# A change to a kernel

A Trainium2 kernel in raw Bass. Each change is traced through the code before it is run; then its result is given, and at the end why.

## The inputs

The reference program's inputs, by name, type and shape:

~~~text
x: float32 [1024, 512]
src: int32 [17408]
dst: int32 [17408]
L0_gnn_W_rel1: float32 [512, 512]
L0_gnn_b_rel1: float32 [512]
L0_gnn_W_root1: float32 [512, 512]
L0_gnn_W_lin1: float32 [512, 512]
L0_gnn_b_lin1: float32 [512]
L0_gnn_W_rel2: float32 [512, 512]
L0_gnn_b_rel2: float32 [512]
L0_gnn_W_root2: float32 [512, 512]
L0_gnn_W_lin2: float32 [512, 512]
L0_gnn_b_lin2: float32 [512]
L0_mix_ln1_s: float32 [2, 512]
L0_mix_ln1_b: float32 [2, 512]
L0_mix_Wq: float32 [2, 512, 512]
L0_mix_bq: float32 [2, 512]
L0_mix_Wk: float32 [2, 512, 512]
L0_mix_bk: float32 [2, 512]
L0_mix_Wv: float32 [2, 512, 512]
L0_mix_bv: float32 [2, 512]
L0_mix_Wo: float32 [2, 512, 512]
L0_mix_bo: float32 [2, 512]
L0_mix_proj: float32 [2, 256, 64]
L0_mix_ln2_s: float32 [2, 512]
L0_mix_ln2_b: float32 [2, 512]
L0_mix_W1: float32 [2, 512, 2048]
L0_mix_b1: float32 [2, 2048]
L0_mix_W2: float32 [2, 2048, 512]
L0_mix_b2: float32 [2, 512]
L0_ffn_router_w: float32 [512, 8]
L0_ffn_w1: float32 [8, 512, 32]
L0_ffn_b1: float32 [8, 32]
L0_ffn_w2: float32 [8, 32, 512]
L0_ffn_b2: float32 [8, 512]
L0_ffn_gamma: float32 [8, 512]
L0_ffn_beta: float32 [8, 512]
~~~

## The kernel

This version passes the check below. Parts that the changes do not touch are left out, as marked.

~~~python
import concourse.bass as bass
from concourse import mybir
from contextlib import ExitStack
N, D, P = 1024, 512, 128
NT, KT = N // P, D // P
H = 2
NH, DH, M = 8, 64, 256
MT = M // P
E_TOT = 2 * 8192 + 1024
EC = E_TOT // P
EP = EC // 2
EXP, EF = 8, 32
FC = 4
LAYERS = 2
EPS_LN, EPS_MOE, EPS_K = 1e-5, 1e-6, 1e-4
DN = float(DH) ** -0.25
SLOTS, PIECES = 4, 2
MIX_SLOTS = 4 + 2 * FC
GNN_SLOTS = 4
N_SLOTS = LAYERS * MIX_SLOTS + LAYERS * GNN_SLOTS
BANKS = 4
f32, f32r = mybir.dt.float32, mybir.dt.float32r
bf16, f16, i32, u32 = mybir.dt.bfloat16, mybir.dt.float16, mybir.dt.int32, mybir.dt.uint32
RMAX = bass.bass_isa.ReduceOp.max
ALU, ACT, AX = mybir.AluOpType, mybir.ActivationFunctionType, mybir.AxisListType
def numbered(names):
    return {name: i for i, name in enumerate(names)}
STEPS = NH // 2 * (NT // 2)
MIX_A = numbered(
    [("n1", h, k) for h in range(H) for k in range(KT)]
    + [("q", m, h) for m in range(KT) for h in range(H)]
    + [("k", m, h) for m in range(KT) for h in range(H)]
    + [("ddq", g, j) for g in range(STEPS) for j in range(2)]
    + [("o", h, k) for h in range(H) for k in range(KT)]
    + [("n2", h, k) for h in range(H) for k in range(KT)]
    + [("f", c, m, h) for c in range(FC) for m in range(KT) for h in range(H)]
)
def attention_order():
    for g in range(STEPS + 2):
        pair, s = divmod(g, NT // 2)
        if s == 0 and g < STEPS:
            yield "ctx", pair
            if pair + 1 < NH // 2:
                yield "ddk", pair + 1
        if g < STEPS:
            yield "ddq", g
        if 1 <= g <= STEPS:
            yield "tr", g - 1
        if g >= 2:
            yield "at", g - 2
def ring_v_attention():
    for what, g in attention_order():
        if what == "ddk":
            yield from (("ddk", g, s, j) for s in range(NT // 2) for j in range(2))
        elif what != "ddq":
            yield from ((what, g, j) for j in range(2))
FFN_ORDER = [("f", 0), ("f", 1), ("g", 0), ("f", 2), ("g", 1), ("f", 3), ("g", 2), ("g", 3)]
MIX_V = numbered(
    [("diag", w, m, h) for w in range(2) for m in range(KT) for h in range(H)]
    + [("ddk", 0, s, j) for s in range(NT // 2) for j in range(2)]
    + [("v", t) for t in range(NT)]
    + list(ring_v_attention())
# ... lines 63 to 65 left out
NA, NV = len(MIX_A), len(MIX_V)
assert NA % BANKS == 0 and NV % BANKS == 0
MIX_SPLIT = numbered([n for n in MIX_A if n[0] in ("n1", "o", "n2", "f")])
NS = len(MIX_SPLIT)
MIX_W = numbered(["q", "k", "v", "o"] + [w for w in FFN_ORDER])
GNN_A = numbered([(w, h, m) for w in ("g", "l") for h in range(H) for m in range(KT)])
GNN_V = numbered([("p", t) for t in range(NT)])
def build(nc, x, ends_c, wstream, cols, rows, projt, gcols, b1col, small, w2, ident_c, headmask_c,
          repl_c, iota_c, pair_c, iota8_c, out):
    ctx = ExitStack()
    with ctx:
        sem = lambda name: ctx.enter_context(nc.semaphore(name))
        sb = lambda name, shape, dt=f32: ctx.enter_context(nc.sbuf_tensor(name, shape, dt))
# ... lines 79 to 87 left out
        ndiag = sb("ndiag", [P, 2, NT, NH])
        stats = sb("stats", [P, NT, 6])
        mv = sb("mv", [P, 2 * NT, 2])
        vare = sb("vare", [P, 2 * NT])
        rstd = sb("rstd", [P, 2 * NT])
# ... lines 93 to 109 left out
        KB = 1024
# ... lines 111 to 117 left out
        at = lambda name, shape, dt, region, skip=0: nc.alloc_sbuf_tensor_at(name, shape, dt, offset=offs[region] + skip)
# ... lines 119 to 121 left out
        Xm = at("xm", [P, NT, D], f32, "xm")
        hT = at("ht_hi", [P, KT, N], f32r, "ht"), at("ht_lo", [P, KT, N], f32r, "ht", 16 * KB)
        qT = at("q_t", [P, KT, N], f32, "q")
        kT = at("k_t", [P, KT, N], f32, "k")
        V = at("v_sb", [P, NT, NH // 2, 2 * (DH + 1)], f32, "v")
        nat = at("nat", [P, NT, D], f32, "nat")
        sq = at("sq", [P, 2, 512], f32, "nat")
        expk = at("expk", [P, 2, NT, M], f32, "nat")
        work = at("work", [P, 4, 512], f32, "work")
        rows_sb = at("rows_sb", [P, 3, D], f32, "rows")
        fT = [(at("f0_hi", [P, KT, N], f32r, "q"), at("f0_lo", [P, KT, N], f32r, "k")),
              (at("f1_hi", [P, KT, N], f32r, "v"), at("f1_lo", [P, KT, N], f32r, "v", 16 * KB))]
# ... lines 134 to 154 left out
        zz = [at(f"z{k}", [P, NT, D], f32, "ht", 16 * KB * k) for k in range(2)]
# ... lines 156 to 164 left out
        psA = ctx.enter_context(nc.psum_tensor("ps_a", [P, BANKS, 512], f32))
        psV = ctx.enter_context(nc.psum_tensor("ps_v", [P, BANKS, 512], f32))
        a_full, a_empty = sem("a_full"), sem("a_empty")
        v_full, v_empty = sem("v_full"), sem("v_empty")
# ... lines 169 to 173 left out
        sq_ready = sem("sq_ready")
        normed = sem("normed")
        var_ready, eps_added, rstd_ready = sem("var_ready"), sem("eps_added"), sem("rstd_ready")
# ... lines 177 to 179 left out
        bias_added = sem("bias_added")
# ... lines 181 to 192 left out
        stats_done, x_normed, nkall_done = sem("stats_done"), sem("x_normed"), sem("nkall_done")
        qmax_done, rden_done, ends_done = sem("qmax_done"), sem("rden_done"), sem("ends_done")
        A_BASE, V_BASE, S_BASE = LAYERS * NA, LAYERS * NV, LAYERS * NS
        GA_T = A_BASE
        GA = GA_T + H * KT
        MA_T = GA + LAYERS * 16
        MA_H = MA_T + H * KT
        GV = V_BASE
        GV_X = GV + LAYERS * NT
        MV_L = GV_X + NT
        MV_O = MV_L + 1
        MV_R = MV_O + 6
        MV_Z = MV_R + 8
        MV_G = MV_Z + 2 * NT
        SP_T = S_BASE
        SP_G = SP_T + H * KT
        SP_M = SP_G + LAYERS * 16
        NORM_X, NORM_MIX = 0, 2 * NT
        NORM_G = LAYERS * NORM_MIX
        NORM_M = NORM_G + NT
        LN_MIX, LN_G, LN_M, LN_Y = 2, 2 + 4 * LAYERS, 4 + 4 * LAYERS, 6 + 4 * LAYERS
        W_GNN = LAYERS * MIX_SLOTS
        def free(i):
            return i + 1
        def done(i):
            return i + (1 + BANKS)
        def hold(engine):
            engine.sem_inc(held, 1)
        def nodes(t):
            return slice(t * P, (t + 1) * P)
        def half(h):
            return slice(h * 512, (h + 1) * 512)
        def pair_bounds(engine, g):
            load = lambda n, least, most: engine.value_load(bound_i[0:1, n, bass.ds(g, 1)], min_val=least, max_val=most)
            return load(0, 0, EP - 1), load(1, 1, EP), load(4, 0, (NT + 1) * EP)
        block = ctx.enter_context(nc.Block())
        @block.sync
        def _(sp):
            sp.dma_start(ident[:], ident_c).then_inc(consts_in, 16)
            sp.dma_start(headmask[:], headmask_c).then_inc(consts_in, 16)
            sp.dma_start(gcol_sb[:], gcols).then_inc(consts_in, 16)
            sp.dma_start(b1_sb[:], b1col).then_inc(consts_in, 16)
            sp.dma_start(iota8[:], iota8_c).then_inc(consts_in, 16)
            sp.dma_start(repl[:], repl_c).then_inc(consts_in, 16)
            for j in range(PIECES):
                sp.dma_start(stage[:, j, :], wstream[0, j]).then_inc(w_in[j], 16)
            with sp.Fori(1, N_SLOTS) as s:
                for j in range(PIECES):
                    sp.wait_ge(w_split, s * PIECES + (j - 1))
                    sp.dma_start(stage[:, j, :], wstream[s, j]).then_inc(w_in[j], 16)
            for t in range(NT):
                sp.wait_ge(v_empty, done(MV_G + 2 * NT + t))
                sp.dma_start(out[t * P:(t + 1) * P, :], Xm[:, t, :]).then_inc(stored, 16)
            sp.wait_ge(stored, 16 * NT)
        @block.tensor
        def _(pe):
# ... lines 249 to 252 left out
            def part(tensors, k, columns):
                return tensors[0][:, k, columns], tensors[1][:, k, columns]
            def weight(slot, k, columns=slice(0, 512)):
                return Whi[:, slot, k, columns], Wlo[:, slot, k, columns]
            def bank_a(i, base=0):
                pe.wait_ge(a_empty, base + free(i))
                return psA[:, i % BANKS, :]
            def bank_v(i, base=0):
                pe.wait_ge(v_empty, base + free(i))
                return psV[:, i % BANKS, :]
            def turn(ps, sources, full):
                for n, source in enumerate(sources):
                    last = nc.tensor.transpose(ps[:, nodes(n)], source, ident[:])
                last.then_inc(full, 1)
            def into_t(w, right, m, h, ps):
                for k in range(KT):
                    last = mm3(ps, w(k, nodes(m)), part(right, k, half(h)), k == 0, k == KT - 1)
                return last
            def into_nat(w, left, t, ps):
                for k in range(KT):
                    last = mm3(ps, part(left, k, nodes(t)), w(k), k == 0, k == KT - 1)
                return last
            def slot_of(n):
                return lambda k, columns=slice(0, 512): weight(n, k, columns)
            pe.wait_ge(consts_in, 96)
            def mix_layer(L):
                a0, v0, s0 = L * NA, L * NV, L * NS
                def bank(ring, name):
                    return bank_a(MIX_A[name], a0) if ring == "a" else bank_v(MIX_V[name], v0)
                def written_a(name):
                    pe.wait_ge(a_empty, a0 + done(MIX_A[name]))
                def written_v(name):
                    pe.wait_ge(v_empty, v0 + done(MIX_V[name]))
                def weight_slot(name):
                    pe.wait_ge(w_split, L * (MIX_SLOTS * PIECES) + (MIX_W[name] + 1) * PIECES)
                    return slot_of(MIX_W[name] % SLOTS)
                def need_split(name):
                    pe.wait_ge(split, s0 + done(MIX_SPLIT[name]))
                def turn_normed(which):
                    for h in range(H):
                        pe.wait_ge(normed, L * NORM_MIX + (NT * (which - 1) + 4 * (h + 1)))
                        for k in range(KT):
                            turn(bank("a", (f"n{which}", h, k)), [nat[:, 4 * h + n, nodes(k)] for n in range(4)], a_full)
                turn_normed(1)
                def diag(w, m, h):
                    i = w * 8 + m * H + h
                    ps = bank("v", ("diag", w, m, h))
                    pe.wait_ge(sq_ready, L * 16 + (i + 1))
                    for n in range(4):
                        last = nc.tensor.matmul(ps[:, 2 * n:2 * n + 2], sq[:, i % 2, nodes(n)], headmask[:],
                                                start=True, stop=True)
                    last.then_inc(v_full, 1)
                behind = None
                for w, name in enumerate(("q", "k")):
                    slot = weight_slot(name)
                    for m in range(KT):
                        for h in range(H):
                            need_split(("n1", h, KT - 1))
                            into_t(slot, hT, m, h, bank("a", (name, m, h))).then_inc(a_full, 1)
                            if behind:
                                diag(*behind)
                            behind = w, m, h
                diag(*behind)
                pe.wait_ge(par_in, L * 32 + 32)
                def scores(source, pair, s, banks, full):
                    for n in range(2):
                        for j in range(2):
                            head = slice(DH * j, DH * (j + 1))
                            last = nc.tensor.matmul(banks[j][:, M * n:M * (n + 1)],
                                                    source[head, pair, nodes(2 * s + n)], proj_sb[head, :],
                                                    start=True, stop=True)
                            if n == 1:
                                last.then_inc(full, 1)
                def ddk(pair):
                    for s in range(NT // 2):
                        scores(kT, pair, s, [bank("v", ("ddk", pair, s, j)) for j in range(2)], v_full)
# ... lines 329 to 369 left out
                for t in range(NT):
                    need_split(("o", t // 4, KT - 1))
                    into_nat(slot, hT, t, bank("v", ("wo", t))).then_inc(v_full, 1)
                turn_normed(2)
                for kind, c in FFN_ORDER:
                    slot = weight_slot((kind, c))
                    if kind == "f":
                        for m in range(KT):
                            for h in range(H):
                                need_split(("n2", h, KT - 1))
                                into_t(slot, hT, m, h, bank("a", ("f", c, m, h))).then_inc(a_full, 1)
                    else:
                        need_split(("f", c, KT - 1, H - 1))
                        for t in range(NT):
                            into_nat(slot, fT[c % 2], t, bank("v", ("g", c, t))).then_inc(v_full, 1)
            with pe.Fori(0, LAYERS) as L:
                mix_layer(L)
            for h in range(H):
                pe.wait_ge(normed, NORM_G + 4 * (h + 1))
                for k in range(KT):
                    turn(bank_a(GA_T + h * KT + k), [xg[:, 4 * h + n, nodes(k)] for n in range(4)], a_full)
# ... lines 391 to 495 left out
        def _(act):
# ... lines 497 to 499 left out
            def evacuate(i, n, base_a, base_s, func, own_wait=False, **how):
                act.wait_ge(a_full, base_a + (i + 1))
                act.wait_ge(split, base_s + free(n))
                if own_wait:
                    hold(act)
                nc.scalar.activation(work[:, n % 4, :], psA[:, i % BANKS, :], func, **how).then_inc(a_empty, 1)
            def mix_layer(L):
                a0, s0, v0 = L * NA, L * NS, L * NV
                act.wait_ge(a_empty, a0 + BANKS)
                act.wait_ge(bias_added, L * 2 * NT + 1)
                act.wait_ge(v_empty, v0 + 1)
                act.dma_start(col_sb[:], cols[L]).then_inc(par_in, 16)
                act.dma_start(proj_sb[:], projt[L]).then_inc(par_in, 16)
                act.dma_start(rows_sb[:], rows[L].partition_broadcast(P)).then_inc(rows_in, 16)
                act.wait_ge(par_in, L * 32 + 32)
                def out(name, func, **how):
                    evacuate(MIX_A[name], MIX_SPLIT[name], a0, s0, func, **how)
                def column(n):
                    return col_sb[:, n:n + 1]
                for h in range(H):
                    for k in range(KT):
                        out(("n1", h, k), ACT.Identity, scale=column(k), bias=column(4 + k))
                for w, (name, dest) in enumerate((("q", qT), ("k", kT))):
                    for m in range(KT):
                        for h in range(H):
                            i, n = MIX_A[(name, m, h)], w * 8 + m * H + h
                            bias = column(8 + 4 * w + m)
                            act.wait_ge(a_full, a0 + (i + 1))
                            if n >= 2:
                                w2_, r = divmod(n - 2, 8)
                                act.wait_ge(v_full, v0 + (MIX_V[("diag", w2_, r // 2, r % 2)] + 1))
                            nc.scalar.activation(sq[:, n % 2, :], psA[:, i % BANKS, :], ACT.Square,
                                                 bias=bias).then_inc(sq_ready, 1)
                            nc.scalar.activation(dest[:, m, half(h)], psA[:, i % BANKS, :],
                                                 ACT.Identity, bias=bias).then_inc(a_empty, 1)
                def exp_k(pair, first, last):
                    act.wait_ge(kbias_ready, L * (NH // 2) + (pair + 1))
                    for n in range(first, last):
                        j, t = divmod(n, NT)
                        nc.scalar.activation(expk[:, j, t, :], expk[:, j, t, :], ACT.Exp, scale=DN,
                                             bias=kbias[:, pair, j, t:t + 1]).then_inc(expk_done, 1)
                exp_k(0, 0, 2 * NT)
                for g in range(STEPS):
                    pair, s = divmod(g, NT // 2)
                    for j in range(2):
                        i = MIX_A[("ddq", g, j)]
                        act.wait_ge(qbias_ready, L * 2 * STEPS + (2 * g + j + 1))
                        if g:
                            act.wait_ge(v_full, v0 + (MIX_V[("tr", g - 1, j)] + 1))
                        for n in range(2):
                            last = nc.scalar.activation(work[:, j, M * n:M * (n + 1)],
                                                        psA[:, i % BANKS, M * n:M * (n + 1)], ACT.Exp, scale=DN,
                                                        bias=qbias[:, g, j, n:n + 1])
                        last.then_inc(a_empty, 1)
                    if s and pair + 1 < NH // 2:
                        exp_k(pair + 1, (0, 6, 11)[s - 1], (6, 11, 16)[s - 1])
                for h in range(H):
                    for k in range(KT):
                        out(("o", h, k), ACT.Copy)
                for h in range(H):
                    for k in range(KT):
                        out(("n2", h, k), ACT.Identity, scale=column(16 + k), bias=column(20 + k))
                for c in range(FC):
                    for m in range(KT):
                        for h in range(H):
                            out(("f", c, m, h), ACT.Gelu_apprx_tanh, bias=column(24 + 4 * c + m))
            with act.Fori(0, LAYERS) as L:
                mix_layer(L)
            def gbias(L, n):
                return gcol_sb[:, bass.ds(L * 8 + n, 1)]
            act.wait_ge(v_empty, done(V_BASE - 1))
            act.wait_ge(bias_added, LAYERS * 2 * NT + 1)
            for t in range(NT):
                act.dma_start(nat[:, t, :], x[t * P:(t + 1) * P, :]).then_inc(x_in, 16)
            act.dma_start(ends_i[:], ends_c).then_inc(ends_in, 16)
            act.dma_start(iota[:], iota_c.partition_broadcast(P)).then_inc(ends_in, 16)
# ... lines 576 to 588 left out
            for m in range(2):
                for h in range(H):
                    i = MA_H + 2 * m + h
                    act.wait_ge(a_full, i + 1)
                    nc.scalar.activation(h1[:, m, half(h)], psA[:, i % BANKS, :], ACT.Relu,
                                         bias=b1_sb[:, m:m + 1]).then_inc(a_empty, 1)
            act.wait_ge(gate_in, 1)
            nc.scalar.activation(gate[:, 1, :], gate[:, 0, :], ACT.Exp).then_inc(gate_exp, 1)
        @block.gpsimd
        def _(pool):
            pool.sem_inc(bias_added, 1)
            nc.gpsimd.memset(nhalf[:], -0.5).then_inc(p_chain, 1)
            pool.wait_ge(p_chain, 1)
            def split_weight(s, slot):
                for j in range(PIECES):
                    whole = slice(2 * j, 2 * j + 2)
                    hi, lo = (w[:, slot, whole, :].rearrange("p a b -> p (a b)") for w in (Whi, Wlo))
                    pool.wait_ge(w_in[j], s * 16 + 16)
                    hold(pool)
                    nc.gpsimd.tensor_copy(hi, stage[:, j, :]).then_inc(w_high, 1)
                    pool.wait_ge(w_high, s * PIECES + (j + 1))
                    nc.gpsimd.tensor_tensor(lo, stage[:, j, :], hi.bitcast(f32), ALU.subtract).then_inc(w_split, 1)
            def inverse_deviation(base, n, columns, eps=EPS_LN):
                pool.wait_ge(var_ready, base + (n + 1))
                hold(pool)
                nc.gpsimd.tensor_scalar(vare[:, columns], mv[:, columns, 1], eps, None, ALU.add).then_inc(eps_added, 1)
                pool.wait_ge(eps_added, base + (n + 1))
                nc.gpsimd.tensor_tensor(rstd[:, columns], vare[:, columns], nhalf[:, columns], ALU.pow).then_inc(rstd_ready, 1)
            def both_halves(base, n, eps=EPS_LN):
                for h in range(H):
                    inverse_deviation(base, n + h, slice(4 * h, 4 * h + 4), eps)
            split_weight(0, 0)
            both_halves(0, 0)
            for n in range(1, 4):
                split_weight(n, n)
            def mix_layer(L):
                a0, v0 = L * NA, L * NV
                w_base = L * MIX_SLOTS
                def load(n, last_user):
                    ring, name = last_user
                    if ring == "a":
                        pool.wait_ge(a_full, a0 + (MIX_A[name] + 1))
                    else:
                        pool.wait_ge(v_full, v0 + (MIX_V[name] + 1))
                    split_weight(w_base + n, n % SLOTS)
                def add_row(r, ready):
                    pool.wait_ge(rows_in, L * 16 + 16)
                    pool.wait_ge(normed, L * NORM_MIX + ready)
                    for t in range(NT):
                        nc.gpsimd.tensor_tensor(Xm[:, t, :], Xm[:, t, :], rows_sb[:, r, :], ALU.add).then_inc(bias_added, 1)
                both_halves(L * 4, LN_MIX)
                add_row(1, NT)
                for pair in range(NH // 2):
                    pool.wait_ge(kmax_ready, L * (NH // 2) + (pair + 1))
                    hold(pool)
                    nc.gpsimd.partition_all_reduce(kall[:, pair, :], kmax1[:, pair, :], P, RMAX).then_inc(kall_ready, 1)
                    for j in range(2):
                        pool.wait_ge(expk_done, L * NH * NT + (2 * pair + j + 1) * NT)
                        hold(pool)
                        e = expk[:, j, :, :].rearrange("p t m -> p (t m)")
                        nc.gpsimd.tensor_scalar(e, e, EPS_K, None, ALU.add).then_inc(expk_eps, 1)
                    if pair < 3:
                        load(4 + pair, (("a", ("q", KT - 1, H - 1)), ("a", ("k", KT - 1, H - 1)), ("v", ("v", NT - 1)))[pair])
                both_halves(L * 4, LN_MIX + 2)
                add_row(2, 2 * NT)
                load(7, ("v", ("wo", NT - 1)))
                for n in range(8, 16):
                    kind, c = FFN_ORDER[n - 8]
                    load(n, ("a", ("f", c, KT - 1, H - 1)) if kind == "f" else ("v", ("g", c, NT - 1)))
            with pool.Fori(0, LAYERS) as L:
                mix_layer(L)
            both_halves(0, LN_G)
            for t in range(NT):
                pool.wait_ge(normed, NORM_G + NT)
                nc.gpsimd.tensor_tensor(Xm[:, t, :], Xm[:, t, :], nat[:, t, :], ALU.add).then_inc(bias_added, 1)
            pool.wait_ge(span_ready, 1)
            nc.gpsimd.partition_all_reduce(span[:].rearrange("p a b -> p (a b)"), span_p[:].rearrange("p a b -> p (a b)"),
# ... lines 666 to 671 left out
            split_weight(W_GNN + 5, 1)
            pool.wait_ge(a_full, GA + 16)
            split_weight(W_GNN + 6, 2)
            split_weight(W_GNN + 7, 3)
# ... lines 676 to 679 left out
        def _(dve):
            dve.sem_inc(v_empty, BANKS)
            dve.sem_inc(split, BANKS)
            def statistics(source, columns):
                for t in columns:
                    last = nc.vector.bn_stats(stats[:, t % NT, :], source(t))
                last.then_inc(stats_done, 1)
            def aggregate(columns, count):
                dve.wait_ge(stats_done, count)
                hold(dve)
                for t in columns:
                    last = nc.vector.bn_aggr(mv[:, t, :], stats[:, t % NT, :])
                last.then_inc(var_ready, 1)
            def normalise(source, dest, sem_, base=0, n=0):
                for h in range(H):
                    tiles = range(4 * h, 4 * h + 4)
                    statistics(source, tiles)
                    aggregate(tiles, base + (n + h + 1))
                for h in range(H):
                    dve.wait_ge(rstd_ready, base + (n + h + 1))
                    for t in range(4 * h, 4 * h + 4):
                        last = nc.vector.tensor_scalar(dest[:, t, :], source(t), mv[:, t, 0:1], rstd[:, t:t + 1],
                                                       ALU.subtract, ALU.mult)
                        if sem_ is not None:
                            last.then_inc(sem_, 1)
                return last
            def split_block(n, base, hi, lo, after=None):
                dve.wait_ge(a_empty, after)
                nc.vector.tensor_copy(hi, work[:, n % 4, :]).then_inc(high, 1)
                dve.wait_ge(high, base + (n + 1))
                nc.vector.tensor_tensor(lo, work[:, n % 4, :], hi.bitcast(f32), ALU.subtract).then_inc(split, 1)
            dve.wait_ge(x_in, 16 * NT)
            normalise(lambda t: nat[:, t, :], Xm, None).then_inc(x_normed, 1)
            dve.wait_ge(x_normed, 1)
            def mix_layer(L):
                a0, v0, s0 = L * NA, L * NV, L * NS
                def job(*name):
                    i = MIX_V[name]
                    dve.wait_ge(v_full, v0 + (i + 1))
                    return psV[:, i % BANKS, :]
                def split_t(name, tensors, k, h):
                    split_block(MIX_SPLIT[name], s0, tensors[0][:, k, half(h)], tensors[1][:, k, half(h)],
                                after=a0 + done(MIX_A[name]))
                dve.wait_ge(v_empty, v0 + BANKS)
                normalise(lambda t: Xm[:, t, :], nat, normed, L * 4, LN_MIX)
                for h in range(H):
                    for k in range(KT):
                        split_t(("n1", h, k), hT, k, h)
                for w in range(2):
                    for m in range(KT):
                        for h in range(H):
                            ps = job("diag", w, m, h)
                            nc.vector.tensor_scalar(ndiag[:, w, 4 * h:4 * h + 4, 2 * m:2 * m + 2],
                                                    ps[:, 0:8].rearrange("p (t j) -> p t j", j=2), -0.5 * DN * DN, None,
                                                    ALU.mult).then_inc(v_empty, 1)
                def ddk(pair):
                    for s in range(NT // 2):
                        for j in range(2):
                            ps = job("ddk", pair, s, j)
                            nc.vector.tensor_scalar(expk[:, j, 2 * s:2 * s + 2, :],
                                                    ps.rearrange("p (t m) -> p t m", m=M), 1.0, -3.0e38, ALU.mult, ALU.max,
                                                    accum_out=kmax[:, pair, j, s:s + 1]).then_inc(v_empty, 1)
                    dve.wait_ge(v_empty, v0 + done(MIX_V[("ddk", pair, NT // 2 - 1, 1)]))
                    nc.vector.tensor_reduce(kmax1[:, pair, :], kmax[:, pair, :, :], axis=AX.X,
                                            op=ALU.max).then_inc(kmax_ready, 1)
# ... lines 745 to 760 left out
                for what, g in attention_order():
# ... lines 762 to 765 left out
                    for j in range(2):
# ... lines 767 to 784 left out
                        else:
# ... lines 786 to 788 left out
                            nc.vector.tensor_tensor(V[:, 2 * s:2 * s + 2, pair, 1 + DH * j:1 + DH * (j + 1)], ps[:, :, 1 - j:1 - j + DH],
                                                    rden[:, g, j, :].unsqueeze(2).to_broadcast([P, 2, DH]),
                                                    ALU.mult).then_inc(v_empty, 1)
                    if what == "ddq" and s == 0 and pair + 1 < NH // 2:
                        k_bias(pair + 1)
                for h in range(H):
                    for k in range(KT):
                        split_t(("o", h, k), hT, k, h)
                def onto_residual(name, t):
                    ps = job(*name)
                    nc.vector.tensor_tensor(Xm[:, t, :], ps, Xm[:, t, :], ALU.add).then_inc(v_empty, 1)
                dve.wait_ge(bias_added, L * 2 * NT + (NT + 1))
                for t in range(NT):
                    onto_residual(("wo", t), t)
                dve.wait_ge(v_empty, v0 + done(MIX_V[("wo", NT - 1)]))
                normalise(lambda t: Xm[:, t, :], nat, normed, L * 4, LN_MIX + 2)
                for h in range(H):
                    for k in range(KT):
                        split_t(("n2", h, k), hT, k, h)
                dve.wait_ge(bias_added, L * 2 * NT + (2 * NT + 1))
                for kind, c in FFN_ORDER:
                    if kind == "f":
                        for m in range(KT):
                            for h in range(H):
                                split_t(("f", c, m, h), fT[c % 2], m, h)
                    else:
                        if c:
                            dve.wait_ge(v_empty, v0 + done(MIX_V[("g", c - 1, NT - 1)]))
                        for t in range(NT):
                            onto_residual(("g", c, t), t)
            with dve.Fori(0, LAYERS) as L:
                mix_layer(L)
            dve.wait_ge(x_in, 2 * 16 * NT)
            dve.wait_ge(v_empty, done(V_BASE - 1))
            normalise(lambda t: nat[:, t, :], xg, normed, 0, LN_G)
            for n in range(H * KT):
                h, k = divmod(n, KT)
                split_block(SP_T + n, 0, hT[0][:, k, half(h)], hT[1][:, k, half(h)], after=done(GA_T + n))
# ... lines 827 to 939 left out
            for q in range(2):
                for m in range(2):
                    for h in range(H):
                        i = MV_R + 4 * q + 2 * m + h
                        dve.wait_ge(v_full, i + 1)
                        nc.vector.tensor_tensor(hm[q][:, m, half(h)], psV[:, i % BANKS, :], h1[:, m, half(h)],
                                                ALU.mult).then_inc(v_empty, 1)
            for q in range(2):
                for t in range(NT):
                    i = MV_Z + q * NT + t
                    dve.wait_ge(v_full, i + 1)
                    nc.vector.tensor_tensor(zz[q][:, t, :], psV[:, i % BANKS, :], Xf[:, t, :], ALU.add).then_inc(v_empty, 1)
                dve.wait_ge(v_empty, done(MV_Z + q * NT + NT - 1))
                columns = range(q * NT, (q + 1) * NT)
                statistics(lambda c: zz[q][:, c - q * NT, :], columns)
                aggregate(columns, LN_Y + q + 1)
            for q in range(2):
                dve.wait_ge(rstd_ready, LN_Y + q + 1)
                then(nc.vector.tensor_tensor(gscale[:, q, :], rstd[:, q * NT:(q + 1) * NT], gate[:, 2 + q, :], ALU.mult))
                for t in range(NT):
# ... lines 960 to 962 left out
                    dve.wait_ge(v_full, i + 1)
                    nc.vector.tensor_tensor(ut[:, u, :], psV[:, i % BANKS, :], ut[:, u, :], ALU.mult).then_inc(v_empty, 1)
                    dve.wait_ge(v_empty, done(i))
                    then(nc.vector.tensor_tensor(Xm[:, t, :], Xm[:, t, :], ut[:, u, :], ALU.add))
# ... lines 967 to 970 left out
def kernel(**inputs):
# ... lines 972 to 978 left out
    def slot(w):
        return w.reshape(PIECES, 2, P, 512).transpose(0, 2, 1, 3).reshape(PIECES, P, 1024)
    def columns(v):
        return v.reshape(-1, P).T
# ... lines 983 to 995 left out
    data = {
# ... lines 997 to 1012 left out
        "iota8_c": np.tile(np.arange(EXP, dtype=np.float32), (P, 1)),
# ... lines 1014 to 1016 left out
    aps = {n: nc.dram_tensor(n, v.shape, mybir.dt.from_np(v.dtype), kind="ExternalInput").ap() for n, v in data.items()}
    out = nc.dram_tensor("out", (N, D), f32, kind="ExternalOutput").ap()
# ... lines 1019 to 1022 left out
~~~

## The check

Each version is built for the chip and then run in the instruction-level simulator with its race detector on. The run must end, and the outputs must be finite and agree with the reference within bounds. A version can fail by a data race, a semaphore race, a deadlock, NaN or inf, wrong values, a read of memory that it has not written, or a refusal by the build. The simulator fills memory that was never written with NaN and refuses most reads of bytes that still belong to an earlier tile. The race detector takes semaphore waits and drains, with what follows from them, as order. Queue order serves between TensorE's matmuls and transposes, except in the row-tile case below; on another engine it does not order a compute instruction's write after an earlier compute instruction's read, whatever the distance. It also counts as data races, when nothing orders them, two engines on one PSUM bank and 32-partition quadrant, reads included; two matmuls from different row tiles of one tiling mode into one bank and quadrant; and two Pool instructions in which different Q7 cores both read or both write the same 16 partitions, the cores being counted from each operand's start partition. A wait on an engine's compute instruction covers its earlier compute instructions. Most reads of SBUF or PSUM bytes last written under another tensor's name are refused, padding included.

## Change 1, to the kernel above

~~~diff
--- before.py
+++ after.py
@@ -26,14 +26,21 @@
 def numbered(names):
     return {name: i for i, name in enumerate(names)}
 STEPS = NH // 2 * (NT // 2)
+def by_halves(product):
+    return [(*product, m, h) for h in range(H) for m in range(KT)]
+def normed_product(turned, product):
+    blocks = by_halves(product)
+    turns = [[(turned, h, k) for k in range(KT)] for h in range(H)]
+    return turns[0] + blocks[:KT - 1] + turns[1] + blocks[KT - 1:]
+QK_ORDER = normed_product("n1", ("q",)) + by_halves(("k",))
+F0_ORDER = normed_product("n2", ("f", 0))
+DIAG_ORDER = [name for name in QK_ORDER if name[0] != "n1"]
 MIX_A = numbered(
-    [("n1", h, k) for h in range(H) for k in range(KT)]
-    + [("q", m, h) for m in range(KT) for h in range(H)]
-    + [("k", m, h) for m in range(KT) for h in range(H)]
+    QK_ORDER
     + [("ddq", g, j) for g in range(STEPS) for j in range(2)]
     + [("o", h, k) for h in range(H) for k in range(KT)]
-    + [("n2", h, k) for h in range(H) for k in range(KT)]
-    + [("f", c, m, h) for c in range(FC) for m in range(KT) for h in range(H)]
+    + F0_ORDER
+    + [block for c in range(1, FC) for block in by_halves(("f", c))]
 )
 def attention_order():
     for g in range(STEPS + 2):
@@ -56,7 +63,7 @@
             yield from ((what, g, j) for j in range(2))
 FFN_ORDER = [("f", 0), ("f", 1), ("g", 0), ("f", 2), ("g", 1), ("f", 3), ("g", 2), ("g", 3)]
 MIX_V = numbered(
-    [("diag", w, m, h) for w in range(2) for m in range(KT) for h in range(H)]
+    [("diag", name) for name in DIAG_ORDER]
     + [("ddk", 0, s, j) for s in range(NT // 2) for j in range(2)]
     + [("v", t) for t in range(NT)]
     + list(ring_v_attention())
@@ -125,6 +132,7 @@
         kT = at("k_t", [P, KT, N], f32, "k")
         V = at("v_sb", [P, NT, NH // 2, 2 * (DH + 1)], f32, "v")
         nat = at("nat", [P, NT, D], f32, "nat")
+        nat1 = at("nat1", [P, NT, D], f32, "k")
         sq = at("sq", [P, 2, 512], f32, "nat")
         expk = at("expk", [P, 2, NT, M], f32, "nat")
         work = at("work", [P, 4, 512], f32, "work")
@@ -208,9 +216,9 @@
         SP_G = SP_T + H * KT
         SP_M = SP_G + LAYERS * 16
         NORM_X, NORM_MIX = 0, 2 * NT
-        NORM_G = LAYERS * NORM_MIX
+        NORM_G = LAYERS * NORM_MIX + NT // 2
         NORM_M = NORM_G + NT
-        LN_MIX, LN_G, LN_M, LN_Y = 2, 2 + 4 * LAYERS, 4 + 4 * LAYERS, 6 + 4 * LAYERS
+        LN_FIRST, LN_MIX, LN_G, LN_M, LN_Y = 2, 4, 4 + 4 * LAYERS, 6 + 4 * LAYERS, 8 + 4 * LAYERS
         W_GNN = LAYERS * MIX_SLOTS
         def free(i):
             return i + 1
@@ -288,31 +296,31 @@
                     return slot_of(MIX_W[name] % SLOTS)
                 def need_split(name):
                     pe.wait_ge(split, s0 + done(MIX_SPLIT[name]))
-                def turn_normed(which):
-                    for h in range(H):
-                        pe.wait_ge(normed, L * NORM_MIX + (NT * (which - 1) + 4 * (h + 1)))
-                        for k in range(KT):
-                            turn(bank("a", (f"n{which}", h, k)), [nat[:, 4 * h + n, nodes(k)] for n in range(4)], a_full)
-                turn_normed(1)
-                def diag(w, m, h):
-                    i = w * 8 + m * H + h
-                    ps = bank("v", ("diag", w, m, h))
+                def turn_normed(name):
+                    which, h, k = name
+                    source = nat1 if which == "n1" else nat
+                    pe.wait_ge(normed, L * NORM_MIX + (NT * (which == "n2") + 4 * (h + 1)))
+                    turn(bank("a", name), [source[:, 4 * h + n, nodes(k)] for n in range(4)], a_full)
+                def diag(i):
+                    ps = bank("v", ("diag", DIAG_ORDER[i]))
                     pe.wait_ge(sq_ready, L * 16 + (i + 1))
                     for n in range(4):
                         last = nc.tensor.matmul(ps[:, 2 * n:2 * n + 2], sq[:, i % 2, nodes(n)], headmask[:],
                                                 start=True, stop=True)
                     last.then_inc(v_full, 1)
-                behind = None
-                for w, name in enumerate(("q", "k")):
-                    slot = weight_slot(name)
-                    for m in range(KT):
-                        for h in range(H):
-                            need_split(("n1", h, KT - 1))
-                            into_t(slot, hT, m, h, bank("a", (name, m, h))).then_inc(a_full, 1)
-                            if behind:
-                                diag(*behind)
-                            behind = w, m, h
-                diag(*behind)
+                products = 0
+                for name in QK_ORDER:
+                    if name[0] == "n1":
+                        turn_normed(name)
+                        continue
+                    which, m, h = name
+                    slot = weight_slot(which)
+                    need_split(("n1", h, KT - 1))
+                    into_t(slot, hT, m, h, bank("a", name)).then_inc(a_full, 1)
+                    if products:
+                        diag(products - 1)
+                    products += 1
+                diag(products - 1)
                 pe.wait_ge(par_in, L * 32 + 32)
                 def scores(source, pair, s, banks, full):
                     for n in range(2):
@@ -370,14 +378,19 @@
                 for t in range(NT):
                     need_split(("o", t // 4, KT - 1))
                     into_nat(slot, hT, t, bank("v", ("wo", t))).then_inc(v_full, 1)
-                turn_normed(2)
+                    if t == NT - 3:
+                        for name in F0_ORDER[:KT]:
+                            turn_normed(name)
                 for kind, c in FFN_ORDER:
                     slot = weight_slot((kind, c))
                     if kind == "f":
-                        for m in range(KT):
-                            for h in range(H):
-                                need_split(("n2", h, KT - 1))
-                                into_t(slot, hT, m, h, bank("a", ("f", c, m, h))).then_inc(a_full, 1)
+                        for name in by_halves(("f", c)) if c else F0_ORDER[KT:]:
+                            if name[0] == "n2":
+                                turn_normed(name)
+                                continue
+                            _, _, m, h = name
+                            need_split(("n2", h, KT - 1))
+                            into_t(slot, hT, m, h, bank("a", name)).then_inc(a_full, 1)
                     else:
                         need_split(("f", c, KT - 1, H - 1))
                         for t in range(NT):
@@ -516,22 +529,23 @@
                     evacuate(MIX_A[name], MIX_SPLIT[name], a0, s0, func, **how)
                 def column(n):
                     return col_sb[:, n:n + 1]
-                for h in range(H):
-                    for k in range(KT):
-                        out(("n1", h, k), ACT.Identity, scale=column(k), bias=column(4 + k))
-                for w, (name, dest) in enumerate((("q", qT), ("k", kT))):
-                    for m in range(KT):
-                        for h in range(H):
-                            i, n = MIX_A[(name, m, h)], w * 8 + m * H + h
-                            bias = column(8 + 4 * w + m)
-                            act.wait_ge(a_full, a0 + (i + 1))
-                            if n >= 2:
-                                w2_, r = divmod(n - 2, 8)
-                                act.wait_ge(v_full, v0 + (MIX_V[("diag", w2_, r // 2, r % 2)] + 1))
-                            nc.scalar.activation(sq[:, n % 2, :], psA[:, i % BANKS, :], ACT.Square,
-                                                 bias=bias).then_inc(sq_ready, 1)
-                            nc.scalar.activation(dest[:, m, half(h)], psA[:, i % BANKS, :],
-                                                 ACT.Identity, bias=bias).then_inc(a_empty, 1)
+                n = 0
+                for name in QK_ORDER:
+                    if name[0] == "n1":
+                        k = name[2]
+                        out(name, ACT.Identity, scale=column(k), bias=column(4 + k))
+                        continue
+                    which, m, h = name
+                    i, dest = MIX_A[name], qT if which == "q" else kT
+                    bias = column(8 + 4 * (which == "k") + m)
+                    act.wait_ge(a_full, a0 + (i + 1))
+                    if n >= 2:
+                        act.wait_ge(v_full, v0 + (MIX_V[("diag", DIAG_ORDER[n - 2])] + 1))
+                    nc.scalar.activation(sq[:, n % 2, :], psA[:, i % BANKS, :], ACT.Square,
+                                         bias=bias).then_inc(sq_ready, 1)
+                    nc.scalar.activation(dest[:, m, half(h)], psA[:, i % BANKS, :],
+                                         ACT.Identity, bias=bias).then_inc(a_empty, 1)
+                    n += 1
                 def exp_k(pair, first, last):
                     act.wait_ge(kbias_ready, L * (NH // 2) + (pair + 1))
                     for n in range(first, last):
@@ -556,13 +570,13 @@
                 for h in range(H):
                     for k in range(KT):
                         out(("o", h, k), ACT.Copy)
-                for h in range(H):
-                    for k in range(KT):
-                        out(("n2", h, k), ACT.Identity, scale=column(16 + k), bias=column(20 + k))
                 for c in range(FC):
-                    for m in range(KT):
-                        for h in range(H):
-                            out(("f", c, m, h), ACT.Gelu_apprx_tanh, bias=column(24 + 4 * c + m))
+                    for name in by_halves(("f", c)) if c else F0_ORDER:
+                        if name[0] == "n2":
+                            k = name[2]
+                            out(name, ACT.Identity, scale=column(16 + k), bias=column(20 + k))
+                        else:
+                            out(name, ACT.Gelu_apprx_tanh, bias=column(24 + 4 * c + name[2]))
             with act.Fori(0, LAYERS) as L:
                 mix_layer(L)
             def gbias(L, n):
@@ -599,8 +613,8 @@
             pool.sem_inc(bias_added, 1)
             nc.gpsimd.memset(nhalf[:], -0.5).then_inc(p_chain, 1)
             pool.wait_ge(p_chain, 1)
-            def split_weight(s, slot):
-                for j in range(PIECES):
+            def split_weight(s, slot, pieces=range(PIECES)):
+                for j in pieces:
                     whole = slice(2 * j, 2 * j + 2)
                     hi, lo = (w[:, slot, whole, :].rearrange("p a b -> p (a b)") for w in (Whi, Wlo))
                     pool.wait_ge(w_in[j], s * 16 + 16)
@@ -617,8 +631,10 @@
             def both_halves(base, n, eps=EPS_LN):
                 for h in range(H):
                     inverse_deviation(base, n + h, slice(4 * h, 4 * h + 4), eps)
-            split_weight(0, 0)
+            split_weight(0, 0, [0])
             both_halves(0, 0)
+            split_weight(0, 0, [1])
+            both_halves(0, LN_FIRST)
             for n in range(1, 4):
                 split_weight(n, n)
             def mix_layer(L):
@@ -636,7 +652,6 @@
                     pool.wait_ge(normed, L * NORM_MIX + ready)
                     for t in range(NT):
                         nc.gpsimd.tensor_tensor(Xm[:, t, :], Xm[:, t, :], rows_sb[:, r, :], ALU.add).then_inc(bias_added, 1)
-                both_halves(L * 4, LN_MIX)
                 add_row(1, NT)
                 for pair in range(NH // 2):
                     pool.wait_ge(kmax_ready, L * (NH // 2) + (pair + 1))
@@ -649,11 +664,13 @@
                         nc.gpsimd.tensor_scalar(e, e, EPS_K, None, ALU.add).then_inc(expk_eps, 1)
                     if pair < 3:
                         load(4 + pair, (("a", ("q", KT - 1, H - 1)), ("a", ("k", KT - 1, H - 1)), ("v", ("v", NT - 1)))[pair])
-                both_halves(L * 4, LN_MIX + 2)
+                both_halves(L * 4, LN_MIX)
                 add_row(2, 2 * NT)
                 load(7, ("v", ("wo", NT - 1)))
                 for n in range(8, 16):
                     kind, c = FFN_ORDER[n - 8]
+                    if n == 15:
+                        both_halves(L * 4, LN_MIX + 2)
                     load(n, ("a", ("f", c, KT - 1, H - 1)) if kind == "f" else ("v", ("g", c, NT - 1)))
             with pool.Fori(0, LAYERS) as L:
                 mix_layer(L)
@@ -680,37 +697,43 @@
         def _(dve):
             dve.sem_inc(v_empty, BANKS)
             dve.sem_inc(split, BANKS)
-            def statistics(source, columns):
+            def statistics(source, columns, last_of=4):
                 for t in columns:
                     last = nc.vector.bn_stats(stats[:, t % NT, :], source(t))
-                last.then_inc(stats_done, 1)
+                    if (t + 1) % last_of == 0:
+                        last.then_inc(stats_done, 1)
             def aggregate(columns, count):
                 dve.wait_ge(stats_done, count)
                 hold(dve)
                 for t in columns:
                     last = nc.vector.bn_aggr(mv[:, t, :], stats[:, t % NT, :])
                 last.then_inc(var_ready, 1)
+            def half_tiles(h):
+                return range(4 * h, 4 * h + 4)
+            def deviations(source, base=0, n=0):
+                for h in range(H):
+                    statistics(source, half_tiles(h))
+                    aggregate(half_tiles(h), base + (n + h + 1))
+            def normalise_half(source, dest, sem_, h, base=0, n=0):
+                dve.wait_ge(rstd_ready, base + (n + h + 1))
+                for t in half_tiles(h):
+                    nc.vector.tensor_scalar(dest[:, t, :], source(t), mv[:, t, 0:1], rstd[:, t:t + 1],
+                                            ALU.subtract, ALU.mult).then_inc(sem_, 1)
             def normalise(source, dest, sem_, base=0, n=0):
-                for h in range(H):
-                    tiles = range(4 * h, 4 * h + 4)
-                    statistics(source, tiles)
-                    aggregate(tiles, base + (n + h + 1))
-                for h in range(H):
-                    dve.wait_ge(rstd_ready, base + (n + h + 1))
-                    for t in range(4 * h, 4 * h + 4):
-                        last = nc.vector.tensor_scalar(dest[:, t, :], source(t), mv[:, t, 0:1], rstd[:, t:t + 1],
-                                                       ALU.subtract, ALU.mult)
-                        if sem_ is not None:
-                            last.then_inc(sem_, 1)
-                return last
+                deviations(source, base, n)
+                for h in range(H):
+                    normalise_half(source, dest, sem_, h, base, n)
             def split_block(n, base, hi, lo, after=None):
                 dve.wait_ge(a_empty, after)
                 nc.vector.tensor_copy(hi, work[:, n % 4, :]).then_inc(high, 1)
                 dve.wait_ge(high, base + (n + 1))
                 nc.vector.tensor_tensor(lo, work[:, n % 4, :], hi.bitcast(f32), ALU.subtract).then_inc(split, 1)
             dve.wait_ge(x_in, 16 * NT)
-            normalise(lambda t: nat[:, t, :], Xm, None).then_inc(x_normed, 1)
-            dve.wait_ge(x_normed, 1)
+            residual = lambda t: Xm[:, t, :]
+            normalise(lambda t: nat[:, t, :], Xm, x_normed)
+            dve.wait_ge(x_normed, NT)
+            deviations(residual, 0, LN_FIRST)
+            normalise_half(residual, nat1, normed, 0, 0, LN_FIRST)
             def mix_layer(L):
                 a0, v0, s0 = L * NA, L * NV, L * NS
                 def job(*name):
@@ -720,18 +743,21 @@
                 def split_t(name, tensors, k, h):
                     split_block(MIX_SPLIT[name], s0, tensors[0][:, k, half(h)], tensors[1][:, k, half(h)],
                                 after=a0 + done(MIX_A[name]))
-                dve.wait_ge(v_empty, v0 + BANKS)
-                normalise(lambda t: Xm[:, t, :], nat, normed, L * 4, LN_MIX)
-                for h in range(H):
-                    for k in range(KT):
-                        split_t(("n1", h, k), hT, k, h)
-                for w in range(2):
-                    for m in range(KT):
-                        for h in range(H):
-                            ps = job("diag", w, m, h)
-                            nc.vector.tensor_scalar(ndiag[:, w, 4 * h:4 * h + 4, 2 * m:2 * m + 2],
-                                                    ps[:, 0:8].rearrange("p (t j) -> p t j", j=2), -0.5 * DN * DN, None,
-                                                    ALU.mult).then_inc(v_empty, 1)
+                for k in range(KT):
+                    split_t(("n1", 0, k), hT, k, 0)
+                normalise_half(residual, nat1, normed, 1, L * 4, LN_FIRST)
+                def minus_half_norms(i):
+                    which, m, h = DIAG_ORDER[i]
+                    ps = job("diag", DIAG_ORDER[i])
+                    nc.vector.tensor_scalar(ndiag[:, int(which == "k"), 4 * h:4 * h + 4, 2 * m:2 * m + 2],
+                                            ps[:, 0:8].rearrange("p (t j) -> p t j", j=2), -0.5 * DN * DN, None,
+                                            ALU.mult).then_inc(v_empty, 1)
+                for i in range(2):
+                    minus_half_norms(i)
+                for k in range(KT):
+                    split_t(("n1", 1, k), hT, k, 1)
+                for i in range(2, len(DIAG_ORDER)):
+                    minus_half_norms(i)
                 def ddk(pair):
                     for s in range(NT // 2):
                         for j in range(2):
@@ -797,29 +823,45 @@
                 def onto_residual(name, t):
                     ps = job(*name)
                     nc.vector.tensor_tensor(Xm[:, t, :], ps, Xm[:, t, :], ALU.add).then_inc(v_empty, 1)
+                def final_residual(name, t, n):
+                    onto_residual(name, t)
+                    dve.wait_ge(v_empty, v0 + done(MIX_V[name]))
+                    statistics(residual, [t])
+                    if t % 4 == 3:
+                        aggregate(half_tiles(t // 4), L * 4 + (n + t // 4 + 1))
                 dve.wait_ge(bias_added, L * 2 * NT + (NT + 1))
                 for t in range(NT):
-                    onto_residual(("wo", t), t)
-                dve.wait_ge(v_empty, v0 + done(MIX_V[("wo", NT - 1)]))
-                normalise(lambda t: Xm[:, t, :], nat, normed, L * 4, LN_MIX + 2)
-                for h in range(H):
-                    for k in range(KT):
-                        split_t(("n2", h, k), hT, k, h)
-                dve.wait_ge(bias_added, L * 2 * NT + (2 * NT + 1))
+                    final_residual(("wo", t), t, LN_MIX)
+                    if t == 4:
+                        normalise_half(residual, nat, normed, 0, L * 4, LN_MIX)
+                    if t == NT - 3:
+                        for name in F0_ORDER[:KT]:
+                            split_t(name, hT, name[2], 0)
+                normalise_half(residual, nat, normed, 1, L * 4, LN_MIX)
                 for kind, c in FFN_ORDER:
                     if kind == "f":
-                        for m in range(KT):
-                            for h in range(H):
-                                split_t(("f", c, m, h), fT[c % 2], m, h)
+                        for name in by_halves(("f", c)) if c else F0_ORDER[KT:]:
+                            if name[0] == "n2":
+                                split_t(name, hT, name[2], 1)
+                            else:
+                                split_t(name, fT[c % 2], *name[2:])
                     else:
                         if c:
                             dve.wait_ge(v_empty, v0 + done(MIX_V[("g", c - 1, NT - 1)]))
+                        else:
+                            dve.wait_ge(bias_added, L * 2 * NT + (2 * NT + 1))
                         for t in range(NT):
-                            onto_residual(("g", c, t), t)
+                            if c < FC - 1:
+                                onto_residual(("g", c, t), t)
+                                continue
+                            final_residual(("g", c, t), t, LN_MIX + 2)
+                            if t == 5:
+                                normalise_half(residual, nat1, normed, 0, L * 4, LN_MIX + 2)
             with dve.Fori(0, LAYERS) as L:
                 mix_layer(L)
             dve.wait_ge(x_in, 2 * 16 * NT)
             dve.wait_ge(v_empty, done(V_BASE - 1))
+            dve.wait_ge(rstd_ready, LN_G)
             normalise(lambda t: nat[:, t, :], xg, normed, 0, LN_G)
             for n in range(H * KT):
                 h, k = divmod(n, KT)
~~~

### Trace

1. Inventory, in diff order.
 - Orders: `QK_ORDER`, `F0_ORDER`, `DIAG_ORDER` renumber `MIX_A`, `MIX_SPLIT` and the diag names of `MIX_V`.
 - `nat1`: [P, 8, 512] f32 in region "k", which kT and f0_lo also use.
 - `NORM_G` rises by 4. `LN_FIRST` = 2, so LN_MIX 4, LN_G 12, LN_M 14, LN_Y 16.
 - PE: turns, products and diags follow the new orders; the h = 0 turns of n2 come after wo tile 5.
 - ACT: evacuation follows the same orders.
 - Pool: weight 0 split in two parts; `both_halves` moved to LN_FIRST, LN_MIX and, at n == 15, LN_MIX + 2.
 - DVE: `statistics` gains `last_of=4`; new `deviations`, `normalise_half`, `final_residual`; x_normed counts tiles; split order changed; one wait on rstd_ready added before the GNN norm.

2. Ring numbering. n1 h0 takes 0..3, q(0..2, h0) takes 4..6, n1 h1 takes 7..10, q(3,0) takes 11. PE, ACT and DVE all go through these lists. The counts are the same as before, so the bank asserts hold. The last users (q,3,1), (k,3,1) and (f,c,3,1) that Pool's `load` names remain last in `by_halves`.

3. Can the first products deadlock? PE issues diag(0) after q(1,0) and diag(1) after q(2,0). ACT at q(2,0) waits for diag 0, which needs only sq_ready 1 from q(0,0). Turn 10 needs a_empty ≥ 11, i.e. seven evacuations, of which q(2,0) is the last; ACT can reach it. DVE does n1 h0 splits, `normalise_half(..., 1, ...)`, diags 0 and 1, then n1 h1 splits. q(0,1) waits for those splits, and DVE needs no diag later than diag 1 to make them. No cycle here.

4. Counts of normed. Four arrive before the loop; layer 0 adds half 1 (8), n2 (12, 16), and next half 0 (20). Layer 1 waits for 20 and 24. The loop ends at 36, and `NORM_G` = 2·16 + 4 = 36. Pool's `add_row(1, NT)` waits for 8, after both reads of Xm; `add_row(2, 2 * NT)` waits for 16. Consistent.

5. Counts of rstd_ready and var_ready. x uses 1, 2; LN_FIRST uses 3, 4; layer 0 wo 5, 6 and g3 7, 8; layer 1's half 1 waits `L * 4 + LN_FIRST + 2` = 8. Layer 1 ends at 12 = LN_G, and `dve.wait_ge(rstd_ready, LN_G)` makes sure Pool has read mv of the unused half before it is rewritten. Agreeing.

6. Is nat1 overwritten or read too early? Its bytes belong to f0_lo, last read by product g2. DVE writes half 0 after `job` of g3 tile 5, whose v_full follows g2 on PE, where matmuls complete in order. kT is written by ACT only after a_full of a k product, later than every n1 turn. PE reads nat1 after normed, under the name nat1. Safe.

7. Does splitting n2 h0 at t == 5 overwrite hT columns that wo still reads? Tiles 6 and 7 read columns 768..1023; the split writes 0..511. Columns 0..511 are read by wo 0..3, covered by v_full of tile 5. PE waits for normed after issuing wo 5, and DVE normalises half 0 after tile 4, so neither waits for the other's later work. Pool gets var_ready 5 from DVE at t = 3. `add_row(2, ...)` follows both normalisations, and DVE waits on bias_added at g0 before touching Xm. Closed.

8. The two removed waits on v_empty before normalise: `final_residual` waits `done(MIX_V[name])` on each tile before bn_stats, tile 7 included, so half 1 of Xm is complete at the next layer's start. In layer 0, `dve.wait_ge(x_normed, NT)` serves, with NT increments made. Covered.

9. Pool at n == 15: `both_halves` precedes load(15), while load(14) needs only g2. DVE at g3 t == 5 waits for rstd half 0, which Pool supplies without g3's tile 7. No cycle.

10. Callers of `statistics`. Old: one increment of stats_done per call. New: `if (t + 1) % last_of == 0: last.then_inc(stats_done, 1)` with last_of 4. `deviations` passes four columns, giving one; `final_residual` gives one at t = 3 and one at t = 7. The unchanged caller near the end passes `columns = range(q * NT, (q + 1) * NT)`, eight columns, with no last_of. Does its `aggregate(columns, LN_Y + q + 1)` still cover all eight?
 - By the LN numbering stats_done stands at LN_Y = 16 there (LN_M's two included; its lines are left out).
 - q = 0: columns 0..7. Column 3 raises it to 17, column 7 to 18. The wait is for 17, met when bn_stats of column 3 completes.
 - `aggregate` then issues bn_aggr for t = 0..7; those for t = 4..7 read `stats[:, 4..7, :]`, written by bn_stats 4..7, whose completion the wait does not cover.
 - q = 1: the wait is for 18, already met by q = 0's second increment. Columns 8..15 raise it to 19 and 20, which nothing here awaits. All eight bn_aggr reads then follow their bn_stats writes without a wait.

11. Does something else order them? `hold(dve)` only increments held. The earlier v_empty wait comes before the bn_stats. The Trainium skill's page on VectorE says that the DRAIN between ops does not make a same-engine read after write safe; it also says that one intervening op removed the staleness in its measurement, and seven stand between here. The check, however, takes waits and drains as order and lets queue order serve only for TensorE. So the stats accesses are unordered, in every schedule.

12. Would another symptom come earlier? The counts are still reached, so nothing hangs; DVE alone makes these increments, in order, so no rival increments meet the wait. Processed in order, the values would be right. The mixing layers' accesses closed in steps 2 to 9. The forecast is a data race on stats in the last normalisation, bn_stats against bn_aggr on the vector engine. The remaining doubt is whether the detector accepts distance for a read after a write.

Verdict before the run: it fails with a data race (chance of passing: 6 in 100).

### Result

The version failed with a data race.

~~~text
RaceCondition: Single-core race (core 0)
READ(stats) without proper synchronization with prior op WRITE(stats) which is DVE instruction #1547, but this READ is only synchronized with DVE instructions through #1546.
Prior Instruction I-8460 : DVE BNStats out=[dt.float32@stats_set+24:[[48, 128], [1, 6]]] in=[dt.float32@z0_93_set+2048:[[4096, 128], [1, 512]]] 
Current Instruction I-8470 : DVE BNStatsAggregate out=[dt.float32@mv_set+8:[[32, 128], [1, 2]]] in=[dt.float32@stats_set+24:[[48, 128], [1, 6]]] 
~~~

## Trying a fix

Step 10 found this fault. Prior I-8460 is bn_stats of column 4 (`stats_set+24`, `z0_93_set+2048`), #1547; I-8470 is its bn_aggr (`mv_set+8`). Synchronization through #1546, column 3, is the early increment. A repair needs one increment per eight-column call, after its last column; `last_of=NT` supplies that.

~~~diff
--- before.py
+++ after.py
@@ -994,5 +994,5 @@
                 dve.wait_ge(v_empty, done(MV_Z + q * NT + NT - 1))
                 columns = range(q * NT, (q + 1) * NT)
-                statistics(lambda c: zz[q][:, c - q * NT, :], columns)
+                statistics(lambda c: zz[q][:, c - q * NT, :], columns, last_of=NT)
                 aggregate(columns, LN_Y + q + 1)
             for q in range(2):
~~~

With `last_of=NT` only columns 7 and 15 increment stats_done, to 17 and 18, exactly what the two waits ask, so each covers all eight bn_stats. The callers in the layers keep four. No storage or wait is added. The remaining risk is a second fault after the reported read, in the tail of the output stage; its printed accesses are otherwise as in the passing version, so that risk is small. Chance of passing: 93 in 100.

The patched version passed the check.

The run confirms that one increment per eight-column call closes the race; the patched version was not run on a chip. The forecast's "to 17 and 18" needs 16 increments before, of which the LN_M share rests on left-out lines; the pass fits it. The patch cures the fault and gives up no overlap or part of the change. Waiting in that `aggregate` for `LN_Y + 2 * (q + 1)` would likely mend it too.

## Why change 1 failed

The deciding rule comes from the check and the message: DVE queue order does not order this read after that write. Before the change, the single increment sat on the last bn_stats of each call, so the wait in `aggregate` covered all eight columns.

On a chip (not run) likely only the checker objects: seven DVE ops (three bn_stats and four bn_aggr) lie between the pair, and the VectorE page measured that one intervening DVE op removed such staleness. It did not measure this pair, and says AWS's compiler wants a semaphore there.

The trace in hindsight. Step 10 decided it, and the message agrees with its uncovered set, "those for t = 4..7 read `stats[:, 4..7, :]`": it names the first of them. The count of 16 before LN_Y is 2 + 2 + 8 + 2 + 2.

The LN_M share rested on left-out lines. The patched version's pass supports it: with one increment per call, the wait for 17 is both reached and covers column 7 only if the count stood at 16. Step 12's doubt about distance is settled for the check: seven instructions between do not serve. The mixing-layer closings of steps 2 to 9 agree with that pass.

To carry over. When a shared helper changes how often it increments a semaphore, recount every caller, the unchanged ones too: the value each waits for must be reached, and not before the last write that the wait has to cover is complete.
